# A change to a kernel

A Trainium2 kernel in raw Bass. Each change is traced through the code before it is run; then its result is given, and at the end why.

## The inputs

The reference program's inputs, by name, type and shape:

~~~text
L0_attn_u: float32 [2, 2048, 512]
L0_attn_W_in: float32 [1160, 512]
L0_attn_conv_w: float32 [640, 1, 4]
L0_attn_conv_b: float32 [640]
L0_attn_W_out: float32 [512, 512]
L0_attn_A_log: float32 [8]
L0_attn_D_param: float32 [8]
L0_attn_dt_bias: float32 [8]
L0_ffn_W_up: float32 [2048, 512]
L0_ffn_W_gate: float32 [2048, 512]
L0_ffn_W_down: float32 [512, 2048]
~~~

## The kernel

This version passes the check below. Parts that the changes do not touch are left out, as marked.

~~~python
from contextlib import ExitStack
import concourse.bass as bass
# ... lines 3 to 8 stand in the diff
AX = mybir.AxisListType
P = 128
B, L, D, E = 2, 2048, 512, 2048
H, N, HD = 8, 64, 64
KD, KE = D // P, E // P
TG = 512
CH = TG // P
NG = B * L // TG
GB = NG // B
NCONV = (D + 2 * N) // P
TAPS = 4
DTW = 32
# ... lines 21 to 24 left out
HT, HE, HK = TG // 2, D // 2, KE // 2
A_MIN = -200.0
def macaron_kernel(nc, u, w_up, w_gate, w_down, w_in, w_out, conv_w, conv_b, head_par, out):
    top = ExitStack()
    def sb(ctx, name, shape, dt=F32):
        return ctx.enter_context(nc.sbuf_tensor(name, shape, dt))
    def ps(ctx, name, shape, dt=F32):
        return ctx.enter_context(nc.psum_tensor(name, shape, dt))
    def sem(ctx, name):
        return ctx.enter_context(nc.semaphore(name))
    def sems(ctx, name, n):
        return [sem(ctx, f"{name}{i}") for i in range(n)]
    with top:
        xa = sb(top, "xa", [P, 3, CH, D])
# ... lines 39 to 46 left out
        xn = sb(top, "xn", [P, CH, D])
        xnt = sb(top, "xnt", [P, KD, TG])
        xtp = [xnt[:, a:a + KD // 2, :].rearrange("p k t -> p (k t)").bitcast(F16) for a in (0, KD // 2)]
        xhi, xlo = (v.rearrange("p (c k t) -> p k c t", c=CH, k=KD) for v in xtp)
        ident = sb(top, "ident", [P, P])
# ... lines 52 to 62 left out
        win = parts[0].rearrange("p (k n) -> p k n", k=KD)
# ... lines 64 to 71 left out
        def after(n):
            return n + 1
        def start_counts(eng, counting, head_start=()):
            ahead = dict(head_start)
            for s in counting:
                eng.sem_inc(s, 1 + ahead.get(s, 0))
# ... lines 78 to 81 left out
        def ffn_part(tag, first):
            ctx = ExitStack()
            with ctx:
# ... lines 85 to 118 left out
                sp_free = sem(ctx, tag + "sp_free")
                pe_free = sem(ctx, tag + "pe_free")
# ... lines 121 to 132 left out
                if first:
# ... lines 134 to 150 left out
                    xn_done = sem(ctx, "xn_done")
                    tr_done = sem(ctx, "tr_done")
# ... lines 153 to 163 left out
                done_before = ()
# ... lines 165 to 193 left out
                def piece(n):
                    w, q, e0, e1 = TERNARY[n]
                    src = raw_q(w, q).rearrange("p (k e) -> p k e", k=4)[:, :, e0:e1]
                    if w < 2:
                        dst = (wu, wg)[w][:, :, q * 512 + e0:q * 512 + e1]
                    elif (q // 2, e0) == (0, HE):
                        dst = b12[:, 4 * q:4 * q + 4, :]
                    else:
                        dst = wd[:, {(0, 0): 0, (1, 0): 1, (1, HE): 2}[q // 2, e0], 4 * (q % 2):4 * (q % 2) + 4, :]
# ... lines 203 to 217 left out
                def two(ap):
                    return ap.rearrange("p (a t) -> p a t", a=2)
                PRODUCT = dict(P1=(0, 1, ((0, 0), (0, 1), (1, 0), (1, 1))), P2=(1, 0, ((0, 0),)), P3=(2, 6, ((0, 1),)),
# ... lines 221 to 232 left out
                def bank(name):
# ... lines 234 to 278 left out
                with nc.Block() as block:
                    @block.sync
                    def _(sp):
                        def turn_sums(g):
# ... lines 283 to 286 left out
                            sp.sem_inc(sp_free, 1)
                            for dst, src in zip(xst, rows[g % 2]):
                                sp.dma_start_transpose(dst.rearrange("p (n t) -> p n t", t=P),
                                                       src.rearrange("p c o d -> p (c o d)")).then_inc(st_turned, 16)
                        def of_group(g):
                            return xa[:, slot(g), :, :].rearrange("p c d -> p (c d)")
                        def load(g, src):
                            sp.dma_start(of_group(g), src[g]).then_inc(x_in, 16)
# ... lines 295 to 302 left out
                        def store_last(g):
# ... lines 304 to 307 left out
                            for column, n in ((1, at), (0, STEPS[-1])):
                                sp.wait_ge(res_done, res_at(g, n))
                                cols = slice(HE * column, HE * (column + 1))
# ... lines 311 to 350 left out
                    def _(pool):
# ... lines 352 to 360 left out
                        def inv_std(g):
                            pool.wait_ge(var_done, after(g + 1))
                            nc.gpsimd.tensor_tensor(rstd[:, :], var[:, :], neg_half[:, :], ALU.pow)\
                              .then_inc(rstd_done, 1)
# ... lines 365 to 371 left out
                        def t_sums(a, b):
                            B11, B21, B22, T4, T1, T2, T3 = (wd[:, i, :, :] for i in range(7))
                            for n in range(a, b):
                                dst, x, y = ((T1, b12, B11), (T3, B22, b12), (T2, B22, T1), (T4, B21, T2))[n // 4]
# ... lines 376 to 382 left out
                        def s_sum(i):
# ... lines 384 to 391 left out
                            dst, a, b, op = ((S1, A21, A22, ALU.add), (S2, S1, A11, ALU.subtract),
# ... lines 393 to 446 left out
                    def _(act):
# ... lines 448 to 461 left out
                        def sign(n):
                            w, m, src, dst = piece(n)
# ... lines 464 to 473 left out
                        def copy_transposed(k):
                            act.wait_ge(tr_done, after(KD + k + 1))
                            nc.scalar.activation(xnt[:, k, :], tr_ps[k % 2][:, :], ACT.Copy).then_inc(xlo_done[k % 2], 1)
# ... lines 477 to 487 left out
                        def silu(g, i):
                            acc = up_ps[i % 2][:, :]
# ... lines 490 to 617 left out
                    def _(dve):
# ... lines 619 to 632 left out
                        def normal(g, c, dst):
                            return nc.vector.tensor_scalar(dst, xa[:, slot(g), c, :], mv[:, c, 0:1],
                                                           rstd[:, c:c + 1], ALU.subtract, ALU.mult)
# ... lines 636 to 682 left out
                        def add_product(g, name):
                            j = ORDER.index(name)
                            dve.wait_ge(down_done, down_at(g, name))
                            for n, (row, column) in enumerate(PRODUCT[name][2]):
                                if n == 0 and j:
                                    dve.wait_ge(res_done, res_at(g, STEPS[j - 1]))
                                dst = xa[:, slot(g), 2 * row:2 * row + 2, HE * column:HE * (column + 1)]
                                src = bank(name).rearrange("p (m d) -> p m d", m=2)
# ... lines 691 to 740 left out
                        def add_tile(t):
# ... lines 742 to 745 left out
                            dst = xa[:, 0, t, :]
# ... lines 747 to 841 left out
                        def mask(n):
                            w, m, src, dst = piece(n)
                            nc.vector.tensor_scalar(m, src, nhalf[:, w:w + 1], None, ALU.is_lt).then_inc(mask_done, 1)
                        def combine(n):
                            w, m, src, dst = piece(n)
# ... lines 847 to 897 left out
                    def _(pe):
                        start_counts(pe, [ug_done, down_done, p_done]
                                     + ([tr_done] if first else []), done_before)
                        def transposes(n, k):
                            if k == 0:
                                pe.wait_ge(xn_done, after(n + 1))
                                if n:
                                    pe.wait_ge(c5_done, after(pair_of(NG, 0)))
                                    pe.wait_ge(hid_done[1], after(HK * NG))
                            if n:
                                pe.wait_ge(xlo_done[k % 2], after(2 * n + k // 2))
                            to = tr_ps[k % 2] if n else first_tr(k)
                            for c in range(CH):
                                last = nc.tensor.transpose(to[:, c * P:(c + 1) * P],
                                                           xn[:, c, k * P:(k + 1) * P], ident[:, :])
                            last.then_inc(tr_done, 1)
                        def up_gate(g, i):
                            pe.wait_ge(hid_done[i % 2], after(HK * g + i // 2))
                            pe.sem_inc(pe_free, 1)
                            up_or_gate(i, 0)
                            up_or_gate(i, 1).then_inc(ug_done, 1)
                        def up_or_gate(i, which, k0=0, k1=KD, acc=None):
                            e, w = block_of(i), (wu, wg)[which]
                            if acc is None:
                                acc = (up_ps, gate_ps)[which][i % 2][:, :]
# ... lines 923 to 931 left out
                        def product(g, name, m, p0=0, p1=HK):
                            weight, kind, _ = PRODUCT[name]
                            j = ORDER.index(name)
                            if m == 0 and p0 == 0:
                                if BANK[j] == 2:
                                    pe.wait_ge(sil_done, after(KE * (g + 1) - 1))
                                else:
                                    before = [k for k in range(j) if BANK[k] == BANK[j]]
                                    pe.wait_ge(res_done, res_at(g, STEPS[before[-1]] if before else 0))
                            if m == 0 and name == "P2":
                                for p in range(p0, p1):
                                    pe.wait_ge(hla_done[p % 2], after(HK // 2 * g + p // 2 + 1))
                            if m == 0 and name == "P3":
                                for p in range(max(p0, p1 - 2), p1):
                                    pe.wait_ge(hlo_done[p % 2], after(HK // 2 * g + p // 2 + 1))
                            pe.sem_inc(pe_free, 1)
                            if first and m == 0 and p0 == 0:
                                pe.wait_ge(tern_done, N_TERN)
                                if name in T_ORDER:
                                    pe.wait_ge(t_done, 4 + 4 * T_ORDER.index(name))
                            at = bank(name)[:, m * HE:(m + 1) * HE]
                            for p in range(p0, p1):
                                for part in (hhi, hlo):
                                    last = nc.tensor.matmul(at, part[:, p, kind, m * P:(m + 1) * P], wd[:, weight, p, :],
                                                            start=(p == 0 and part is hhi and (m == 0 or name != "P3")),
                                                            stop=(p == HK - 1 and part is hlo), skip_group_check=(name == "P3"))
                            if m == 1 and p1 == HK:
                                last.then_inc(down_done, 1)
# ... lines 960 to 1013 left out
                        def of_pair(p, name, acc, fresh):
                            w, o = SEVEN[name]
                            pe.sem_inc(pe_free, 1)
# ... lines 1017 to 1080 left out
                        if first:
# ... lines 1082 to 1103 left out
                            up_or_gate(2, 0, acc=first_up(2)).then_inc(up_done, 1)
# ... lines 1105 to 1121 left out
        def ssm_part():
            ctx = ExitStack()
            with ctx:
# ... lines 1125 to 1148 left out
                dx, dtxe = xa[:, 1, 0, :].rearrange("p (k i) -> p k i", k=KD), xa[:, 1, 1, :]
# ... lines 1150 to 1159 left out
                wide = [ps(ctx, f"s_wide{i}", [P, 512]) for i in range(2)]
# ... lines 1161 to 1163 left out
                bc = ps(ctx, "s_bc", [P, D])
                st_ps = ps(ctx, "s_st", [P, D])
# ... lines 1166 to 1171 stand in the diff
                rstd_done = sem(ctx, "s_rstd_done")
                xn_done = sem(ctx, "s_xn_done")
                wide_free = sems(ctx, "s_wide_free", 2)
                tr_done = sem(ctx, "s_tr_done")
                conv_in = sem(ctx, "s_conv_in")
                dta_in = sem(ctx, "s_dta_in")
                pe_free = sem(ctx, "s_pe_free")
                dt_in = sem(ctx, "s_dt_in")
                z_in = sem(ctx, "s_z_in")
                dec_in = sem(ctx, "s_dec_in")
                pad_done = sem(ctx, "s_pad_done")
                tap_done = sem(ctx, "s_tap_done")
                xhi_done = sem(ctx, "s_xhi_done")
                xc_done = sem(ctx, "s_xc_done")
# ... lines 1186 to 1188 left out
                exp_done = sem(ctx, "s_exp_done")
                sp_step = sem(ctx, "s_sp_step")
                a_done = sem(ctx, "s_a_done")
                z_done = sem(ctx, "s_z_done")
# ... lines 1193 to 1198 left out
                bt_done = sem(ctx, "s_bt_done")
# ... lines 1200 to 1202 left out
                sp_free = sem(ctx, "s_sp_free")
# ... lines 1204 to 1221 left out
                set_done = sem(ctx, "s_set_done")
                a_exp_done = sem(ctx, "s_a_exp_done")
# ... lines 1224 to 1240 stand in the diff
                def follower(g):
                    return (g[0], 1) if g[1] == 0 else (g[0] + 1, 0)
                def tile(g, c):
                    return c if g is BEHIND else GB * CH * g[1] + CH * g[0] + c
                def wide_use(g, k):
                    return k % 2, W_ALL // 2 * order(g) + k // 2
                def behind_bank(k):
                    return (wide[wide_use(BEHIND, 0)[0]], wide[wide_use(BEHIND, 1)[0]], bc, turn)[k][:, :]
                def taken(eng, g, k):
                    bank, before = wide_use(g, k)
# ... lines 1251 to 1256 stand in the diff
                    return ap.unsqueeze(2).to_broadcast([ap.shape[0], ap.shape[1], n])
                def to_end(c):
# ... lines 1259 to 1265 left out
                EVE = (GB - 1, 0)
# ... lines 1267 to 1272 left out
                def final(g, c):
                    return (g is EVE or g is LAST) and c == CH - 1
                def all_groups(eng, group):
                    with eng.Fori(0, GB - 1) as j:
                        for b in range(B):
                            group((j, b), follower((j, b)), (j + 1, b))
                    group(EVE, LAST, None)
                    group(LAST, None, BEHIND)
                with nc.Block() as block:
                    @block.sync
                    def _(sp):
                        def move_c(f):
                            n = order(f)
                            sp.wait_ge(xc_done, after(NCONV * n + 1))
# ... lines 1287 to 1294 stand in the diff
                            q = CH * order(g) + c
                            sp.wait_ge(res_done, after(q + 1))
                            sp.dma_start(out_v[:, bass.ds(tile(g, c), 1), :], xa[:, 0, c, :]).then_inc(chunks_out, 16)
                        def spread_z(f, c):
                            sp.wait_ge(z_out, 16 * (order(f) + 1))
                            sp.sem_inc(sp_free, 1)
                            if f is not FIRST:
                                sp.wait_ge(scan_done, after(CH * order(f) + c - 1))
                                sp.sem_inc(sp_free, 1)
                            sp.dma_start(db[:, c % 2, :], z_rows[f[1], c:c + 1, :].to_broadcast([P, H * P])).then_inc(db_in[c % 2], 16)
                        def spread_e(f, c):
                            sp.wait_ge(e_out, 16 * (order(f) + 1))
                            sp.sem_inc(sp_free, 1)
                            if f is not FIRST:
                                sp.wait_ge(s1_done, after(CH * order(f) + c - 1))
                                sp.sem_inc(sp_free, 1)
# ... lines 1311 to 1314 left out
                        def keep_rows(f):
                            sp.wait_ge(z_done, after(order(f) + 1))
                            sp.sem_inc(sp_free, 1)
                            sp.dma_start(z_rows[f[1], :, :].rearrange("c (h i) -> (c h) i", h=H), zrow[0:CH * H, :]).then_inc(z_out, 16)
                            sp.wait_ge(e_done, after(order(f) + 1))
# ... lines 1320 to 1331 stand in the diff
                        spread_z(FIRST, 1)
                        def group(g, front, ahead):
                            for c in range(CH):
# ... lines 1335 to 1338 left out
                                if c == 0:
                                    if g is EVE:
                                        load(BEHIND)
                                    elif g is not LAST:
                                        load(ahead)
                                    if front is not None:
                                        move_c(front)
                                else:
# ... lines 1347 to 1351 left out
                                        spread_e(front, 0)
                                        spread_z(front, 1)
# ... lines 1354 to 1359 stand in the diff
                                load_chunk(front, CH - 1)
                        all_groups(sp, group)
                        sp.wait_ge(cc_in, 48 * NG)
                    @block.gpsimd
                    def _(pool):
                        start_counts(pool, [rstd_done, nmr_done, dx_done, dtxe_done, cd_done, lx_done], done_before)
# ... lines 1366 to 1371 left out
                        def inv_std(f):
                            pool.wait_ge(var_done, after(order(f) + 1))
                            pool.wait_ge(xn_done, after(order(f)))
                            nc.gpsimd.tensor_tensor(rstd[:, :], var[:, :], neg_half[:, :], ALU.pow).then_inc(rstd_done, 1)
                            pool.wait_ge(rstd_done, after(order(f) + 1))
                            pool.wait_ge(nmean_done, order(f))
                            nc.gpsimd.tensor_tensor(nmr[:, :], nmean[:, :], rstd[:, :], ALU.mult).then_inc(nmr_done, 1)
                        def inner(g, c):
                            q = CH * order(g) + c
                            pool.wait_ge(scan_done, after(q + 1))
                            pool.wait_ge(bt_done, after(q + 1))
# ... lines 1383 to 1396 left out
                        def direct(g, c):
                            q, b = CH * order(g) + c, g[1]
                            if c == 0:
                                pool.wait_ge(xc_done, after(NCONV * (order(g) + 1)))
                            pool.wait_ge(y1_done, after(q))
                            nc.gpsimd.tensor_tensor(dx, xc[:, b, 0:KD, cols(c)], over(chan_d, P), ALU.mult)\
                              .then_inc(dx_done, 1)
                        def group(g, front, ahead):
                            for c in range(CH):
# ... lines 1406 to 1408 left out
                                if final(g, c):
                                    pool.sem_inc(dtxe_done, 1)
# ... lines 1411 to 1413 left out
                                if (n := next_chunk(g, c, front)) is not None:
                                    inner(*n)
                                    readout(*n)
# ... lines 1417 to 1423 stand in the diff
                        readout(FIRST, 0)
                        direct(FIRST, 0)
# ... lines 1426 to 1440 stand in the diff
                            b, blk, n = f[1], CONV[i], NCONV * order(f) + i
                            bank, _ = wide_use(f, w_conv(f, i))
                            act.wait_ge(conv_in, after(n + 1))
                            act.wait_ge(tap_done, after((TAPS - 1) * n))
                            nc.scalar.activation(xpad[:, 0:TAPS - 1], hist[:, b, blk, :], ACT.Copy)
                            nc.scalar.activation(xpad[:, TAPS - 1:], wide[bank][:, :], ACT.Copy).then_inc(pad_done, 1)
                            act.wait_ge(pad_done, after(n + 1))
                            nc.scalar.activation(hist[:, b, blk, :], wide[bank][:, TG - TAPS + 1:], ACT.Copy)
                            nc.scalar.activation(xc[:, b, blk, :], wide[bank][:, :], ACT.Identity,
                                                 bias=cvb[:, blk:blk + 1], scale=cvw[:, blk, TAPS - 1:TAPS])\
                              .then_inc(wide_free[bank], 1)
                        def conv_end(f, i):
                            b, blk, n = f[1], CONV[i], NCONV * order(f) + i
                            act.wait_ge(tap_done, after((TAPS - 1) * (n + 1)))
                            nc.scalar.activation(xc[:, b, blk, :], xc[:, b, blk, :], ACT.Silu).then_inc(xc_done, 1)
                        def gate(f, i):
                            bank, _ = wide_use(f, w_z(f, i))
                            act.wait_ge(z_in, after(KD * order(f) + i + 1))
                            if f is LAST:
                                nc.scalar.activation(zs[:, f[1], :, cols(i)], wide[bank][:, :].rearrange("p (k t) -> p k t", k=KD),
                                                     ACT.Silu).then_inc(wide_free[bank], 1)
                            else:
                                nc.scalar.activation(zs[:, f[1], i, :], wide[bank][:, :], ACT.Silu).then_inc(wide_free[bank], 1)
                        def copy_dta(f, g):
                            act.wait_ge(dta_in, after(order(f) + 1))
                            if f is FIRST:
                                nc.scalar.activation(zs[:, f[1], KD - 1, :], out_ps[:, :], ACT.Copy).then_inc(first_dta_done, 1)
                                return
                            bank, _ = wide_use(f, W_DTA)
                            act.wait_ge(y4_done, after(CH * order(g)))
                            nc.scalar.activation(zs[:, f[1], KD - 1, :], wide[bank][:, :], ACT.Copy).then_inc(wide_free[bank], 1)
                        def softplus_exp(f):
                            act.wait_ge(abs_done, after(order(f) + 1))
                            nc.scalar.activation(sp_t[:, 1, :], sp_t[:, 0, :], ACT.Exp).then_inc(exp_done, 1)
                        def decays(f):
                            bank, _ = wide_use(f, w_dec(f))
                            src, free = (out_ps, first_dec_done) if f is FIRST else (wide[bank], wide_free[bank])
                            act.wait_ge(dec_in, after(order(f) + 1))
                            nc.scalar.activation(zrow[0:CH * H, 1:P], src[0:CH * H, 1:P], ACT.Exp).then_inc(z_done, 1)
                            nc.scalar.activation(arow[0:CH * H, :], src[0:CH * H, 0:P], ACT.Exp).then_inc(free, 1)
                        def copy_bt(g, c):
# ... lines 1482 to 1484 left out
                                act.wait_ge(st_done, after(q - 1))
# ... lines 1486 to 1501 stand in the diff
                                    softplus_exp(front)
                                if front is not None:
# ... lines 1504 to 1506 left out
                                    if c == 3:
# ... lines 1508 to 1518 stand in the diff
                                if front is not None and c == CH - 1:
                                    if front is not LAST:
# ... lines 1521 to 1524 left out
                        for r in range(2):
                            nc.scalar.activation(chan_d[half(r), :], head_d[half(r), r:H:2], ACT.Copy).then_inc(chan_done, 1)
# ... lines 1527 to 1532 left out
                        conv_start(FIRST, 1)
# ... lines 1534 to 1540 stand in the diff
                        conv_end(FIRST, 3)
# ... lines 1542 to 1547 stand in the diff
                    @block.vector
                    def _(dve):
                        start_counts(dve, [stat_done, mv_done, var_done, tap_done, bias_done, abs_done, sp_step, a_done, e_done,
                                           scan_done, dtx_done, y1_done, y4_done, s1_done, s2_done, res_done], done_before)
                        def stats(f, c0=0, c1=CH):
                            dve.wait_ge(x_in, 16 * order(f))
                            for c in range(c0, c1):
                                nc.vector.bn_stats(stat[:, c, :], xa[:, 2, c, :]).then_inc(stat_done, 1)
# ... lines 1556 to 1562 left out
                        def low_parts(k0, k1):
# ... lines 1564 to 1567 left out
                        def taps(f, i):
                            b, blk, n = f[1], CONV[i], NCONV * order(f) + i
                            dve.wait_ge(pad_done, after(n + 1))
# ... lines 1571 to 1576 left out
                        def softplus_start(f):
                            bank, _ = wide_use(f, W_DT)
                            src, free = (turn, first_dt_done) if f is FIRST else (wide[bank], wide_free[bank])
# ... lines 1580 to 1593 left out
                        def softplus_end(f, part):
# ... lines 1595 to 1601 left out
                            if part == 0:
                                dve.wait_ge(exp_done, after(n + 1))
# ... lines 1604 to 1643 left out
                        def group(g, front, ahead):
                            b = g[1]
                            for c in range(CH):
# ... lines 1647 to 1662 left out
                                if c == 1 and ahead is not None:
                                    stats(ahead, CH // 2, CH)
                                    dve.wait_ge(stat_done, after(CH * order(ahead) + CH))
# ... lines 1666 to 1671 left out
                                if final(g, c):
                                    dve.sem_inc(s1_done, 1)
                                    dve.sem_inc(s2_done, 1)
# ... lines 1675 to 1719 left out
                        nc.vector.tensor_copy(eye[:, :].rearrange("p (h i) -> p h i", h=H),
                                              ident[:, :].unsqueeze(1).to_broadcast([P, H, P])).then_inc(eye_done, 1)
# ... lines 1722 to 1729 left out
                    def _(pe):
                        def product(f, k):
# ... lines 1732 to 1757 stand in the diff
                        def project_dta(f):
# ... lines 1759 to 1765 stand in the diff
                            acc = turn if f is FIRST else product(f, W_DT)
                            pe.wait_ge(dta_done_on(f)[0], dta_done_on(f)[1])
                            for c in range(CH):
                                last = nc.tensor.transpose(acc[:, cols(c)], zs[:, f[1], KD - 1, cols(c)], ident[:, :])
                            last.then_inc(dt_in, 1)
                        def dta_done_on(f):
                            bank, before = wide_use(f, W_DTA)
                            return (first_dta_done, 1) if f is FIRST else (wide_free[bank], after(before + 1))
                        def project_z(f, i, m0=0, m1=KD):
                            acc = product(f, w_z(f, i)) if m0 == 0 else wide[wide_use(f, w_z(f, i))[0]]
                            if f is LAST:
# ... lines 1777 to 1786 stand in the diff
                        def turn_decays(f):
                            pe.wait_ge(a_done, after(order(f) + 1))
                            acc = out_ps if f is FIRST else product(f, w_dec(f))
                            if f is FIRST:
                                pe.wait_ge(first_dta_done, 1)
                            nc.tensor.matmul(acc[0:CH * H, 0:P], a32, ident[:, :], start=True, stop=True).then_inc(dec_in, 1)
                        def chunk_start(g, c):
                            q, b = CH * order(g) + c, g[1]
                            if c == 0:
                                pe.wait_ge(xc_done, after(NCONV * order(g) + 1))
                                pe.wait_ge(cc_in, 48 * (order(g) + 1))
                            pe.wait_ge(bt_done, after(q))
                            pe.sem_inc(pe_free, 1)
                            nc.tensor.matmul(bc[:, 0:P], xc[:, b, 4, cols(c)], cz[:, b, cols(c)], start=True, stop=True)
                            nc.tensor.transpose(bc[:, P:2 * P], xc[:, b, 4, cols(c)], ident[:, :]).then_inc(bc_done, 1)
                        def turn_x(g, c):
                            q, b = CH * order(g) + c, g[1]
                            if c == 0:
                                pe.wait_ge(xc_done, after(NCONV * (order(g) + 1)))
                            pe.wait_ge(dtx_done, after(q))
                            for k in range(KD):
                                last = nc.tensor.transpose(turn[:, cols(k)], xc[:, b, k, cols(c)], ident[:, :])
                            last.then_inc(xt_done, 1)
                        def chunk_y(g, c):
# ... lines 1811 to 1815 left out
                            pe.sem_inc(pe_free, 1)
# ... lines 1817 to 1820 left out
                            pe.sem_inc(pe_free, 1)
# ... lines 1822 to 1827 left out
                        def chunk_state(g, c):
                            q = CH * order(g) + c
                            if final(g, c):
                                pe.sem_inc(st_done, 1)
                                return
                            pe.wait_ge(dtxe_done, after(q + 1))
                            pe.sem_inc(pe_free, 1)
# ... lines 1835 to 1838 left out
                        def project_out(g, c, k0=0, k1=KD):
                            q = CH * order(g) + c
                            if k0 == 0:
                                pe.wait_ge(y4_done, after(q + 1))
                                pe.wait_ge(res_done, after(q))
                            for k in range(k0, k1):
                                last = nc.tensor.matmul(out_ps[:, :], yv[:, k, :], wout[:, k, :],
                                                        start=(k == 0), stop=(k == KD - 1))
                            if k1 == KD:
# ... lines 1848 to 1859 stand in the diff
                                    project_out(g, c - 1)
                                elif g is LAST:
                                    project_out(EVE, CH - 1, KD // 2, KD - 1)
                                if front is not None:
# ... lines 1864 to 1868 left out
                                    if c:
                                        project_conv(front, c + 1, 0, KD // 2 if front is LAST else KD)
                                if g is LAST and c > 1:
                                    project_z(g, c, KD // 2, KD)
                                elif g is LAST and c == 0:
# ... lines 1874 to 1878 left out
                                if front is LAST and c:
# ... lines 1880 to 1882 left out
                                elif front is not None and c:
                                    project_z(front, c - 1)
# ... lines 1885 to 1894 stand in the diff
                                project_out(g, CH - 1, 0, KD // 2)
# ... lines 1896 to 1899 left out
                        start_counts(pe, [tr_done, conv_in, dta_in, dt_in, z_in, dec_in, bc_done, xt_done, y_done, st_done,
                                          out_done], done_before)
# ... lines 1902 to 1948 left out
~~~

## The check

Each version is built for the chip and then run in the instruction-level simulator with its race detector on. The run must end, and the outputs must be finite and agree with the reference within bounds. A version can fail by a data race, a semaphore race, a deadlock, NaN or inf, wrong values, a read of memory that it has not written, or a refusal by the build. The simulator fills memory that was never written with NaN and refuses most reads of bytes that still belong to an earlier tile.

## Change 1, to the kernel above

~~~diff
--- before.py
+++ after.py
@@ -3,6 +3,7 @@
 from concourse import mybir
 F32 = mybir.dt.float32
 F16 = mybir.dt.float16
+U16 = mybir.dt.uint16
 F8 = mybir.dt.float8e4
 ALU = mybir.AluOpType
 ACT = mybir.ActivationFunctionType
@@ -1166,6 +1167,9 @@
                 out_ps = ps(ctx, "s_out", [P, D])
                 x_in = sem(ctx, "s_x_in")
                 r_in = sem(ctx, "s_r_in")
+                split_done = sem(ctx, "s_split_done")
+                rows_turned = sem(ctx, "s_rows_turned")
+                xnt_done = sem(ctx, "s_xnt_done")
                 stat_done = sem(ctx, "s_stat_done")
                 mv_done = sem(ctx, "s_mv_done")
                 var_done = sem(ctx, "s_var_done")
@@ -1224,17 +1228,17 @@
                 chan_done = sem(ctx, "s_chan_done")
                 a_neg_done = sem(ctx, "s_a_neg_done")
                 done_before = ((stat_done, CH), (mv_done, 1), (var_done, 1), (rstd_done, 1), (xn_done, 1), (tr_done, KD),
-                               *zip(wide_free, (KD // 2 + 2, KD // 2 + 1)))
+                               *zip(wide_free, (2, 1)))
                 N_SET = 6
-                W_TR, W_BC, W_DTA, W_DT, W_ALL = (0, 1, 2, 3), 4, 5, 6, 16
+                W_BC, W_DTA, W_DT, W_ALL = 0, 1, 2, 12
                 CONV = (4, 0, 1, 2, 3)
-                FIRST, LAST, BEHIND = (0, 0), (GB - 1, 1), (GB, 0)
+                FIRST, SECOND, LAST, BEHIND = (0, 0), (0, 1), (GB - 1, 1), (GB, 0)
                 def w_conv(f, i):
-                    return ((W_BC, 7, 8, 9, 11) if f is LAST else (7, 9, 10, 12, 14) if f is FIRST else (W_BC, 7, 8, 10, 13))[i]
+                    return ((W_BC, 3, 4, 5, 7) if f is LAST else (3, 5, 6, 8, 10) if f is FIRST else (W_BC, 3, 4, 6, 9))[i]
                 def w_z(f, i):
-                    return ((12, 13, 14, 15) if f is LAST else (8, 11, 13, 15) if f is FIRST else (9, 11, 14, 15))[i]
+                    return ((8, 9, 10, 11) if f is LAST else (4, 7, 9, 11) if f is FIRST else (5, 7, 10, 11))[i]
                 def w_dec(f):
-                    return 10 if f is LAST else 12
+                    return 6 if f is LAST else 8
                 SP_STEPS, SP_HALF = 15, 9
                 def order(g):
                     return 2 * g[0] + g[1]
@@ -1251,6 +1255,12 @@
                     eng.wait_ge(wide_free[bank], after(before + 1))
                 def cols(c):
                     return slice(c * P, (c + 1) * P)
+                def xt(f):
+                    return xn if f[1] else xnt
+                def words(ap):
+                    return ap.bitcast(U16).rearrange("p n (x two) -> p n x two", two=2)
+                def planes(ap):
+                    return ap.rearrange("p n x -> p (n x)").bitcast(U16).rearrange("p (k two t) -> p k two t", k=KD, two=2)
                 def heads(ap):
                     return ap.rearrange("p (h n) -> p h n", n=HD)
                 def over(ap, n):
@@ -1287,8 +1297,16 @@
                             for dst in (cz[half(0), f[1], :], cc[half(0), f[1], :], cc[half(1), f[1], :]):
                                 sp.dma_start(dst, xc[N:2 * N, f[1], 4, :]).then_inc(cc_in, 16)
                         def load(f):
-                            sp.wait_ge(xn_done, after(order(f)))
+                            if f is SECOND:
+                                sp.wait_ge(xn_done, after(1))
+                            else:
+                                sp.wait_ge(xnt_done, after(2 * (order(f) - 1)))
                             sp.dma_start(xa[:, 2, :, :], out_v[:, bass.ds(tile(f, 0), CH), :]).then_inc(x_in, 16)
+                        def turn_rows(f):
+                            sp.wait_ge(split_done, after(2 * order(f)))
+                            sp.sem_inc(sp_free, 1)
+                            src, dst = (ap.rearrange("p n x -> p (n x)").bitcast(F16) for ap in (xt(f)[:, :, :], xa[:, 2, :, :]))
+                            sp.dma_start_transpose(dst.rearrange("p (n t) -> p n t", t=P), src).then_inc(rows_turned, 16)
                         def load_chunk(f, c):
                             sp.dma_start(xa[:, 0, c, :], out_v[:, bass.ds(tile(f, c), 1), :]).then_inc(r_in, 16)
                         def store_chunk(g, c):
@@ -1320,12 +1338,13 @@
                             sp.sem_inc(sp_free, 1)
                             sp.dma_start(e_rows[f[1], :, :].rearrange("c (h i) -> (c h) i", h=H), erow[0:CH * H, :]).then_inc(e_out, 16)
                         start_counts(sp, [], done_before)
-                        load((0, 1))
+                        load(SECOND)
                         for c in range(CH):
                             load_chunk(FIRST, c)
                         sp.wait_ge(rows_out, 16 * NG)
                         sp.wait_ge(set_done, N_SET)
                         move_c(FIRST)
+                        turn_rows(SECOND)
                         keep_rows(FIRST)
                         spread_z(FIRST, 0)
                         spread_e(FIRST, 0)
@@ -1354,6 +1373,8 @@
                                     if front is not None:
                                         sp.wait_ge(chunks_out, 16 * (CH * order(g) + c))
                                         load_chunk(front, c - 1)
+                                    if c == CH - 2 and ahead is not None and ahead is not BEHIND:
+                                        turn_rows(ahead)
                             store_chunk(g, CH - 1)
                             if front is not None:
                                 sp.wait_ge(chunks_out, 16 * (CH * order(g) + CH))
@@ -1417,7 +1438,7 @@
                                     direct(*n)
                                 if c == 1 and ahead is not None:
                                     inv_std(ahead)
-                        inv_std((0, 1))
+                        inv_std(SECOND)
                         pool.wait_ge(chan_done, 2)
                         pool.wait_ge(scan_done, after(1))
                         inner(FIRST, 0)
@@ -1426,15 +1447,26 @@
                         all_groups(pool, group)
                     @block.scalar
                     def _(act):
-                        start_counts(act, [*wide_free, pad_done, xc_done, exp_done, z_done, bt_done, xn_done], done_before)
-                        def copy_transposed(f, k):
-                            bank, _ = wide_use(f, W_TR[k])
-                            act.wait_ge(tr_done, after(KD * order(f) + k + 1))
-                            nc.scalar.activation(xnt[:, k, :], wide[bank][:, :], ACT.Copy).then_inc(wide_free[bank], 1)
+                        start_counts(act, [*wide_free, split_done, xnt_done, pad_done, xc_done, exp_done, z_done, bt_done, xn_done], done_before)
+                        def split_rows(f):
+                            if f is SECOND:
+                                act.wait_ge(tr_done, after(KD))
+                            else:
+                                act.wait_ge(z_in, after(KD * (order(f) - 1)))
+                            act.wait_ge(xn_done, after(order(f) + 1))
+                            for w in range(2):
+                                nc.scalar.activation(planes(xt(f)[:, :, :])[:, :, w, :].rearrange("p k (c x) -> p c k x", c=CH),
+                                                     words(xa[:, 2, :, :])[:, :, :, w].rearrange("p c (k x) -> p c k x", k=KD),
+                                                     ACT.Copy).then_inc(split_done, 1)
+                        def join_rows(f):
+                            act.wait_ge(rows_turned, 16 * order(f))
+                            for w in range(2):
+                                nc.scalar.activation(words(xt(f)[:, :, :])[:, :, :, w], planes(xa[:, 2, :, :])[:, :, w, :], ACT.Copy)\
+                                  .then_inc(xnt_done, 1)
                         def high_parts(k0, k1):
                             act.wait_ge(z_in, after(KD * order(LAST) + CH))
                             for k in range(k0, k1):
-                                act.wait_ge(tr_done, after(KD * order(BEHIND) + k + 1))
+                                act.wait_ge(tr_done, after(KD + k + 1))
                                 nc.scalar.activation(xhi[:, k], by_tile(behind_bank(k)), ACT.Copy, scale=XS)\
                                   .then_inc(xhi_done, 1)
                         def conv_start(f, i):
@@ -1486,16 +1518,12 @@
                             nc.scalar.activation(bt[:, c % 2, :], bc[:, 0:P + N], ACT.Copy).then_inc(bt_done, 1)
                         def normal(f):
                             act.wait_ge(nmr_done, after(order(f)))
-                            act.wait_ge(tr_done, after(KD * order(f)))
                             for c in range(CH):
-                                last = nc.scalar.activation(xn[:, c, :], xa[:, 2, c, :], ACT.Identity,
+                                last = nc.scalar.activation(xa[:, 2, c, :], xa[:, 2, c, :], ACT.Identity,
                                                             bias=nmr[:, c:c + 1], scale=rstd[:, c:c + 1])
                             last.then_inc(xn_done, 1)
                         def group(g, front, ahead):
                             for c in range(CH):
-                                if front is not None and c == 0:
-                                    for k in range(KD):
-                                        copy_transposed(front, k)
                                 if (n := next_chunk(g, c, front)) is not None:
                                     copy_bt(*n)
                                 if front is not None and c == 1:
@@ -1508,11 +1536,16 @@
                                         decays(front)
                                     conv_end(front, c)
                                     conv_start(front, c + 1)
+                                    if c == 2 and ahead is not None:
+                                        normal(ahead)
+                                        split_rows(ahead)
+                                    if c == CH - 1 and ahead is not None:
+                                        join_rows(ahead)
                                     if c and front is not LAST:
                                         gate(front, c - 1)
                                 if g is LAST:
                                     gate(g, c)
-                                if c == 2 and ahead is not None:
+                                if g is LAST and c == 2:
                                     normal(ahead)
                                 if g is LAST and c == CH - 1:
                                     high_parts(0, KD)
@@ -1534,7 +1567,8 @@
                         conv_end(FIRST, 1)
                         conv_start(FIRST, 2)
                         gate(FIRST, 1)
-                        normal((0, 1))
+                        normal(SECOND)
+                        split_rows(SECOND)
                         conv_end(FIRST, 2)
                         conv_start(FIRST, 3)
                         gate(FIRST, 2)
@@ -1542,6 +1576,7 @@
                         decays(FIRST)
                         conv_start(FIRST, 4)
                         copy_bt(FIRST, 0)
+                        join_rows(SECOND)
                         gate(FIRST, 3)
                         conv_end(FIRST, 4)
                         all_groups(act, group)
@@ -1732,26 +1767,26 @@
                             bank, before = wide_use(f, k)
                             pe.wait_ge(wide_free[bank], after(before))
                             return wide[bank]
-                        def transposes(f, k0, k1):
+                        def transposes(k0, k1):
                             if k0 == 0:
-                                pe.wait_ge(xn_done, after(order(f) + 1))
+                                pe.wait_ge(xn_done, after(order(BEHIND) + 1))
                             for k in range(k0, k1):
-                                if f is BEHIND and k > 1:
+                                if k > 1:
                                     pe.wait_ge(dtx_done, after(CH * order(LAST) + CH))
                                     acc = behind_bank(k)
                                 else:
-                                    acc = product(f, W_TR[k])
+                                    acc = product(BEHIND, k)
                                 for c in range(CH):
-                                    last = nc.tensor.transpose(acc[:, cols(c)], xn[:, c, cols(k)], ident[:, :])
+                                    last = nc.tensor.transpose(acc[:, cols(c)], xa[:, 2, c, cols(k)], ident[:, :])
                                 last.then_inc(tr_done, 1)
                         def project_conv(f, i, k0=0, k1=KD):
-                            if i == 0:
-                                taken(pe, f, W_TR[2])
-                                taken(pe, f, W_TR[3])
+                            if i == 0 and f is not FIRST:
+                                pe.wait_ge(xnt_done, after(2 * order(f)))
+                                pe.sem_inc(pe_free, 1)
                             acc = product(f, w_conv(f, i)) if k0 == 0 else wide[wide_use(f, w_conv(f, i))[0]]
                             row = H + D + CONV[i] * P
                             for k in range(k0, k1):
-                                last = nc.tensor.matmul(acc[:, :], win[:, k, row:row + P], xnt[:, k, :],
+                                last = nc.tensor.matmul(acc[:, :], win[:, k, row:row + P], xt(f)[:, k, :],
                                                         start=(k == 0), stop=(k == KD - 1))
                             if k1 == KD:
                                 last.then_inc(conv_in, 1)
@@ -1759,7 +1794,7 @@
                             acc = out_ps if f is FIRST else product(f, W_DTA)
                             pe.sem_inc(pe_free, 1)
                             for k in range(KD):
-                                last = nc.tensor.matmul(acc[DTW * k:DTW * (k + 1), :], win[:, k, 0:DTW], xnt[:, k, :],
+                                last = nc.tensor.matmul(acc[DTW * k:DTW * (k + 1), :], win[:, k, 0:DTW], xt(f)[:, k, :],
                                                         start=True, stop=True, skip_group_check=True)
                             last.then_inc(dta_in, 1)
                         def project_dt(f):
@@ -1777,10 +1812,10 @@
                                 for m in range(m0, m1):
                                     for k in range(KD):
                                         last = nc.tensor.matmul(acc[:, cols(m)], win[:, k, H + m * P:H + (m + 1) * P],
-                                                                xnt[:, k, cols(i)], start=(k == 0), stop=(k == KD - 1))
+                                                                xt(f)[:, k, cols(i)], start=(k == 0), stop=(k == KD - 1))
                             else:
                                 for k in range(KD):
-                                    last = nc.tensor.matmul(acc[:, :], win[:, k, H + i * P:H + (i + 1) * P], xnt[:, k, :],
+                                    last = nc.tensor.matmul(acc[:, :], win[:, k, H + i * P:H + (i + 1) * P], xt(f)[:, k, :],
                                                             start=(k == 0), stop=(k == KD - 1))
                             if m1 == KD:
                                 last.then_inc(z_in, 1)
@@ -1848,12 +1883,7 @@
                                 last.then_inc(out_done, 1)
                         def group(g, front, ahead):
                             for c in range(CH):
-                                if front is not None and c == 0:
-                                    transposes(front, 0, 2)
-                                    turn_x(g, c)
-                                    transposes(front, 2, KD)
-                                else:
-                                    turn_x(g, c)
+                                turn_x(g, c)
                                 if (n := next_chunk(g, c, front)) is not None:
                                     chunk_start(*n)
                                 if c:
@@ -1885,10 +1915,10 @@
                                 if g is LAST and c < CH - 1:
                                     project_z(g, c + 1, 0, KD // 2 if c else KD)
                                 elif g is LAST:
-                                    transposes(BEHIND, 0, KD // 2)
+                                    transposes(0, KD // 2)
                                 chunk_state(g, c)
                             if g is LAST:
-                                transposes(BEHIND, KD // 2, KD)
+                                transposes(KD // 2, KD)
                             if front is not None and front is not LAST:
                                 project_z(front, CH - 1)
                             if g is EVE:
~~~

### Trace

1. Hunks in order.
 - `U16` added.
 - Semaphores `split_done`, `rows_turned`, `xnt_done` added.
 - `done_before` for `wide_free` becomes (2, 1). The `W_*`, `w_conv`, `w_z`, `w_dec` indices drop by 4, and `W_ALL` is 12. `SECOND` is named.
 - Helpers `xt` (`xn` or `xnt`), `words`, `planes`.
 - SP: `load` waits on `xnt_done`. New `turn_rows` transposes `xt(f)` into `xa[:, 2]`, in the prologue and at c = 2.
 - Pool: a name only.
 - ACT: `copy_transposed` goes; `split_rows` and `join_rows` come; `high_parts` waits on a new `tr_done` count; `normal` writes in place.
 - PE: `transposes` is for BEHIND only and reads `xa[:, 2]`. `project_conv` waits on `xnt_done`. Conv, dta and z read `xt(f)`.

2. PSUM bank uses.
 - FIRST: dta and dt go to `out_ps` and `turn`, and W_BC is unused, so uses 0, 1, 2 never happen. Bank 0 skips two and bank 1 skips one, which is (2, 1).
 - The rest of FIRST is conv 3,5,6,8,10 and z 4,7,9,11: each of 3..11 once. `w_dec` gives 8, but FIRST's decays use `out_ps`.
 - Middle: 0,3,4,6,9 with 5,7,10,11, dta 1, dt 2, dec 8: all twelve.
 - LAST: 0,3,4,5,7 with 8..11, 1, 2, 6: all twelve.
 - A shift by 4 keeps parity. BEHIND k = 0 waits for `wide_free[0]` at after(48) = 49: 1 start count plus 8 groups of 6. Closed.

3. Does the value path give the transpose?
 - `words(xa)[.., w]` is half w of each fp32. `planes` has 4096 halfwords as k = 4, two = 2, t = 512. Split puts half w of x[token p, c, 128k + x] at offset 1024k + 512w + 128c + x.
 - The DMA views this as 32 blocks of 128, with n = 8k + 4w + c. `dst.rearrange("p (n t) -> p n t", t=P)` has the form `turn_sums` uses. Block n transposed puts row x, token p, at 128n + p.
 - `planes(xa)[:, k, w, 128c + p]` on partition x is therefore feature 128k + x of token 128c + p. Join interleaves the halves into `xt[:, k, token]`, the layout the matmuls read. Values agree.

4. Is a U16 copy on ScalarE exact? The Trainium skill's ScalarE page gives FP32 internal compute; 0..65535 is exact there. These operands are all in SBUF, so the PSUM narrow-write rule does not apply. Patterns have at most three free dims. The transpose has a 2-byte dtype, SBUF destination, 128 partitions and the SP queue, as the skill's DMA page asks. All crossbar transposes here come from SP, so there is no second stream.

5. Can the F16 view produce a NaN fault? Low halves of fp32 viewed as F16 will sometimes have an all-ones exponent. The DMA only moves 2-byte words, and ScalarE reads them as U16, so no arithmetic sees them. The skill does not say that a transpose inspects values. A finiteness test on DMA data in the simulator would be met here; it remains a risk.

6. `normal` in place on `xa[:, 2]`. Earlier readers are the `bn_stats`. Pool's `inv_std` follows `var_done`, then `nmr_done`, which `normal` awaits. The removed `tr_done` wait guarded `xn`, which `normal` no longer writes. `xn_done` starts at 1 + 1 = 2 and reaches 3 for SECOND. `split_rows` waits after(2) = 3. Closed.

7. Split overwrites `xt(f)`: who still reads it?
 - SECOND writes `xn`. `tr_done` starts at 1 + 4 = 5 and the wait is after(4) = 5.
 - f = (1, 0), order 2: writes `xnt`, waits `z_in` after(4) = 5. That is all four z of FIRST, whose conv and dta matmuls were issued earlier; the skill states MATMULs complete in program order.
 - Order 7: after(24) covers orders 0..5. Order 5 is the last reader of `xn`. Order 6 reads `xnt` and does not touch it. Closed.

8. `turn_rows` and `join_rows`. SECOND: `split_done` goes 1 to 3, wait after(2) = 3. The DMA then writes `xa[:, 2]`, which split has finished reading. `rows_turned` starts at 0; join waits 16. At order 7: split wait after(14) = 15 and rows wait 112, the seventh DMA. Each next split follows the previous join on ACT, so no two of these DMAs are in flight on the semaphore. `project_conv(f, 0)` waits `xnt_done` after(2·order): 3 for SECOND, 15 for LAST. FIRST reads the `xnt` left by the previous part, and its `product` still waits on `wide_free`. Closed.

9. `load(f)` over `xa[:, 2]`. Order 2 waits after(2) = 3: join of SECOND complete. BEHIND waits after(14) = 15: join of LAST, which happens in the group of order 5. EVE has `ahead` None, so nothing else uses the slot. SECOND waits `xn_done` ≥ 2, the start value. Closed.

10. Could SP block the queue? Prologue: `move_c(FIRST)`, then `turn_rows(SECOND)`, needing ACT's split after `gate(FIRST, 1)`. That part of ACT asks for `late_in`, `set_done`, FIRST's convs, dta, softplus and z, and the statistics, none of which waits for the turn. `copy_bt(FIRST, 0)` needs `cc_in`, issued before the turn. `join_rows(SECOND)` then meets a DMA whose wait is already possible. In a group, SP at c = 2 waits for split at ACT's c = 2, while join is at c = 3. `decays(front)` is also at ACT's c = 3, so the visible `spread_e(front, 0)` is not needed by ACT's c = 2. Lines 1335 to 1338 and 1347 to 1351 are left out; the visible calls show no cycle.

11. BEHIND. The new `normal(ahead)` in the front branch is skipped in LAST, where `front` is None, and `if g is LAST and c == 2` runs it once. `xn_done` becomes 10, the wait is after(9) = 10. `transposes` raises `tr_done` from 5 to 9; `high_parts` waits 6..9. `low_parts` has left-out lines. Whether the next `ffn_part` wants raw `xa[:, 2]` or `xn` rests on the left-out `slot`; the printed `load(g, src)` refills a group's slot from DRAM.

12. Symbolic j: `f is SECOND` is true only for the named tuple, and `xt(f)` tests the static f[1]. The loop's (j+1, b) takes the general branch with valid values at order 2 as well.

13. Weighing. The riskiest new access is the transpose from `xt(f)` into the `xa[:, 2]` just split. It is closed by `sp.wait_ge(split_done, after(2 * order(f)))`, and on the far side by `act.wait_ge(rows_turned, 16 * order(f))`. What remains is the F16 view of raw halves and left-out consumers of `tr_done` and raw `xa[:, 2]`. No printed line fails, so the forecast is a pass.

Verdict before the run: it passes the check (chance of passing: 71 in 100).

### Result

The version produced NaN or inf.

~~~text
NonfiniteError: xn has 8143 nan elements, 1.5531539916992188%
~~~

## Trying a fix

Step 5 names this risk. `NonfiniteError` counts 8143 elements as 1.5531539916992188% of `xn`, so 524288 halves, the `bitcast(F16)` in `turn_rows`. One low half in 32 has an all-ones exponent, about 8192. Moved words need the `U16` of `words` and `planes`.

~~~diff
--- before.py
+++ after.py
@@ -1306,5 +1306,5 @@
                             sp.wait_ge(split_done, after(2 * order(f)))
                             sp.sem_inc(sp_free, 1)
-                            src, dst = (ap.rearrange("p n x -> p (n x)").bitcast(F16) for ap in (xt(f)[:, :, :], xa[:, 2, :, :]))
+                            src, dst = (ap.rearrange("p n x -> p (n x)").bitcast(U16) for ap in (xt(f)[:, :, :], xa[:, 2, :, :]))
                             sp.dma_start_transpose(dst.rearrange("p (n t) -> p n t", t=P), src).then_inc(rows_turned, 16)
                         def load_chunk(f, c):
~~~

The transpose moves the same 2-byte words to the same places, now typed as the integers that `split_rows` writes and `join_rows` reads, so no bit pattern is a NaN. Counts and space stay. The new risk is that the build takes only float 2-byte types for a transposing DMA. The first fault may also have hidden a later one, such as a left-out reader of raw `xa[:, 2]` after BEHIND. A pass is the likelier outcome. Chance of passing: 72 in 100.

The patched version passed the check.

The pass confirms that the F16 typing of the DMA operands raised the error and that the build accepts `U16` for this transpose. The patch only quiets the check: addresses, bytes and waits are as before, and the patched version was not run on a chip. It gives up no overlap and no part of the change. It also leaves no trace of the feared later fault under this check.

## Why change 1 failed

The rule is read from the message and the passing run together: the simulator tests a float-typed DMA source for finite values, whether or not any arithmetic follows.

The DMA page of the Trainium skill places a cast where source and destination dtypes differ or the destination is float32r, and both sides were F16, so a chip would likely move the same bytes. That page lists bf16 and fp16 for the transpose; uint16 there rests on the build and the simulator run alone.

The earlier kernel built this `xnt` with `nc.tensor.transpose` on fp32, so no raw halves were viewed as floats there.

The trace in hindsight. Step 5 reached the spot and let it go: it rested on "no arithmetic sees them" and kept the finiteness test only as a risk.

The printed code showed the exposure. `split_rows` reads through `words` and writes through `planes`, both `U16`, while `turn_rows` says `bitcast(F16)` on the same bytes. With 262144 low halves in the source, a NaN pattern is practically certain on ordinary data, so only the existence of the test was in doubt when step 13 forecast a pass. Its statement that no printed line fails is false: the printed `bitcast(F16)` line in `turn_rows` is the one that fails.

Steps 3 and 8, on the layout and on the waits around the transpose, hold in the patched version.

To carry over. When a change moves raw halves of fp32 values through a DMA, check the dtype of the view at the DMA itself: under a simulator that tests float sources for finite values, an fp16 view of mantissa bits is NaN about once in 32 low halves.
